# Mixture of eight experts, two per token, with Winograd block products

A Trainium2 kernel in Tile, and a series of changes to it. Each change is traced through the code, then its result is given.

The kernel routes 4096 tokens to two of eight experts, builds slot tables, and then runs each expert's two layers over gathered slots. `first_layers` and `second_layers` are generators that the main loop advances in turn. Between their stages `turn` pops deferred work from `background`, by the counts in `PACE`, and one entry from `fetches`. In `layer1` TensorE forms Winograd products of blocks in the four `ps_1` banks, most of them split again into sub-products. GpSimd builds the left sums in `wsum`, VectorE builds the right sub-sums in `right_sub` and adds PSUM terms into `beside`, and ScalarE applies bias and `Relu`. `second_layers` accumulates four groups per expert in `acc0` and `acc2`, then scatters weighted rows to `out`; the code runs in written order under `tc.manual_schedule()`, and recorded data dependencies order the engines.

## The inputs

The reference program's inputs, by name, type and shape:

~~~text
x: float32 [4, 1024, 512]
cond_256: float32 [4, 128]
L0_cond_q_right: float32 [4, 128]
L0_cond_spectral_gate: float32 [1, 1, 1, 128]
L0_ffn_gate_w: float32 [8, 512]
L0_ffn_fc1_w: float32 [8, 2048, 512]
L0_ffn_fc1_b: float32 [8, 1, 2048]
L0_ffn_fc2_w: float32 [8, 2048, 512]
L0_ffn_fc2_b: float32 [8, 1, 512]
~~~

## The kernel

This version passes the check below. Parts that the changes do not touch are left out, as marked.

~~~python
from contextlib import ExitStack
import concourse.bass as bass
import concourse.tile as tile
from concourse import mybir
from concourse.ap import dram_disjoint_views
from concourse.masks import make_identity, make_upper_triangular
from concourse._compat import with_exitstack
F32 = mybir.dt.float32
BF16 = mybir.dt.bfloat16
F16 = mybir.dt.float16
I32 = mybir.dt.int32
AF = mybir.ActivationFunctionType
ALU = mybir.AluOpType
AX = mybir.AxisListType
PSUM = bass.MemoryType.PSUM
P = 128
D = 512
NJ = 4
E = 8
K = 2
H = 2048
N = 4096
NT = N // P
CAP = K * (N // E)
NS = E * CAP // P
HALF = 512
PER = HALF // P
NG = 4
HG = H // NG
HB = HG // 2
NHC = H // P
DB = D // 2
EPS = 1e-8
CW = 32
QT = P // CW
SIGN_L = ((1, -1, -1, -1), (1, 1, -1, 1), (1, 1, 1, -1), (1, -1, 1, 1))
SIGN_R = ((1, 1, 1, 1), (-1, 1, -1, 1), (-1, 1, 1, -1), (-1, -1, 1, 1))
# ... lines 38 to 50 left out
):
    nc = tc.nc
    V = nc.vector
    const = ctx.enter_context(tc.tile_pool(name="const", bufs=1))
    wpool = ctx.enter_context(tc.tile_pool(name="wpool", bufs=2))
    wsum = ctx.enter_context(tc.tile_pool(name="wsum", bufs=1))
    dram = ctx.enter_context(tc.tile_pool(name="dram", bufs=1, space=bass.MemoryType.DRAM))
    choice = dram.tile([N, 4], F32, name="choice")
    q_sb = const.tile([P, 33 + NJ * E], F32, name="q_sb")
    gw_sb = q_sb[:, 33:].rearrange("p (i e) -> p i e", e=E)
    b1_sb = const.tile([P, E, NHC], F32, name="b1_sb")
    nc.sync.dma_start(q_sb, small)
    nc.scalar.dma_start(b1_sb, b1)
    ident = const.tile([P, P], F32, name="ident")
    picked = const.tile([P, NT, 4], F32, name="picked")
    M = const.tile([P, NJ, NJ], F32, name="M")
    slot_tok = const.tile([P, NS], I32, name="slot_tok")
    slot_add = const.tile([P, NS], I32, name="slot_add")
    slot_cho = const.tile([P, NS], I32, name="slot_cho")
    def load_w1(k):
        e, g = divmod(k, NG)
        w = wpool.tile([P, 2, 2, 2, HB], F32, tag="w1", name=f"w1_{k}")
        nc.sync.dma_start(w, w1[e, g])
        return w
    def load_w2(k):
        e, g = divmod(k, NG)
        w = wpool.tile([P, 2, 2, D], F32, tag="w2", name=f"w2_{k}")
        nc.sync.dma_start(
            w, w2[e, g * HG : (g + 1) * HG, :].rearrange("(a c p) d -> p a c d", p=P, c=2)
        )
        return w
    def sums(pool, tag, k, shape, b11, b12, b21, b22, minus=False):
        t = [pool.tile(shape, F32, tag=f"{tag}{i}", name=f"{tag}{i}_{k}") for i in range(4)]
        G = nc.gpsimd
        steps = [
            lambda: G.tensor_tensor(t[0], b12, b11, ALU.subtract),
            lambda: G.tensor_tensor(t[1], b22, t[0], ALU.subtract),
            lambda: G.tensor_tensor(t[2], *((b12, b22) if minus else (b22, b12)), ALU.subtract),
            lambda: G.tensor_tensor(t[3], b21, t[1], ALU.subtract),
        ]
        return [b11, b21, b22, t[3], t[0], t[1], t[2]], steps
    def left1(k, w):
        s = [wsum.tile([P, 2, HB], F32, tag=f"s{i}", name=f"s{i}_{k}") for i in range(4)]
        G = nc.gpsimd
        steps = [
            lambda: G.tensor_tensor(s[0], w[:, 1, 0], w[:, 1, 1], ALU.add),
            lambda: G.tensor_tensor(s[1], s[0], w[:, 0, 0], ALU.subtract),
            lambda: G.tensor_tensor(s[2], w[:, 0, 0], w[:, 1, 0], ALU.subtract),
            lambda: G.tensor_tensor(s[3], w[:, 0, 1], s[1], ALU.subtract),
        ]
        return [w[:, 0, 0], w[:, 0, 1], s[3], w[:, 1, 1], s[0], s[1], s[2]], steps
    HS = HALF // 2
    def left_sub(k, n, block):
        G = nc.gpsimd
        t = wsum.tile([P, 4, P], F32, tag=f"sub{n}", name=f"sub{n}_{k}")
        def b(m, c):
            return block[:, c, m * P : (m + 1) * P]
        steps = [
            lambda: G.tensor_tensor(t[:, 0], b(1, 0), b(1, 1), ALU.add),
            lambda: G.tensor_tensor(t[:, 1], t[:, 0], b(0, 0), ALU.subtract),
            lambda: G.tensor_tensor(t[:, 2], b(0, 0), b(1, 0), ALU.subtract),
            lambda: G.tensor_tensor(t[:, 3], b(0, 1), t[:, 1], ALU.subtract),
        ]
        return [b(0, 0), b(0, 1), t[:, 3], b(1, 1), t[:, 0], t[:, 1], t[:, 2]], steps
    def right_sub(pool, e, n, block):
        t = pool.tile([P, 4, HS], F32, tag=f"xsub{n}", name=f"xsub{n}_{e}")
        def b(c, h):
            return block[:, c, h * HS : (h + 1) * HS]
        steps = [
            lambda: V.tensor_tensor(t[:, 0], b(0, 1), b(0, 0), ALU.subtract),
            lambda: V.tensor_tensor(t[:, 1], b(1, 1), t[:, 0], ALU.subtract),
            lambda: V.tensor_tensor(t[:, 2], b(1, 1), b(0, 1), ALU.subtract),
            lambda: V.tensor_tensor(t[:, 3], b(1, 0), t[:, 1], ALU.subtract),
        ]
        return [b(0, 0), b(1, 0), b(1, 1), t[:, 3], t[:, 0], t[:, 1], t[:, 2]], steps
    def right2(k, w):
        return sums(
            wsum,
            "t",
            k,
            [P, 2, DB],
            w[:, 0, :, :DB],
            w[:, 0, :, DB:],
            w[:, 1, :, :DB],
            w[:, 1, :, DB:],
            minus=True,
        )
    KE = K * E
    TG = 16
    GROUPS = NT // TG
    TC = 8
    BIG = 1.5 * 2.0**23
    PT = CAP // P
    WIDE = 40.0
    with ExitStack() as rctx:
        rctx.enter_context(tc.manual_schedule())
        rp = rctx.enter_context(tc.tile_pool(name="rp", bufs=1))
        xp = rctx.enter_context(tc.tile_pool(name="xp", bufs=GROUPS * NJ))
        gp = rctx.enter_context(tc.tile_pool(name="gp", bufs=2))
        oh = rctx.enter_context(tc.tile_pool(name="oh", bufs=2))
        rps = rctx.enter_context(tc.tile_pool(name="rps", bufs=2, space=PSUM))
        tps = rctx.enter_context(tc.tile_pool(name="tps", bufs=1, space=PSUM))
        def bank(pool, tag, n=""):
            return pool.tile([P, 512], F32, tag=tag, name=f"{tag}{n}")
        xb = {}
        for g in range(GROUPS):
            for j in range(NJ):
                xb[g, j] = xp.tile([P, QT, TG * CW], F32, tag="xb", name=f"xb{g}_{j}")
                nc.sync.dma_start(xb[g, j], xt[g, j])
        w1_next, w2_next = load_w1(0), load_w2(0)
        sign = rp.tile([P, 2, NJ, NJ], F32, name="sign")
# ... lines 162 to 167 left out
        eps = rp.tile([P, 1], F32, name="eps")
        V.memset(eps, EPS)
        PK = 2
        Gw = rp.tile([P, PK, NJ, CW], F32, name="Gw")
        V.memset(Gw, 0.0)
        make_identity(nc, ident)
        upper = rp.tile([P, P], BF16, name="upper")
        make_upper_triangular(nc, upper, 1.0, diag=False)
        ones = rp.tile([P, P], BF16, name="ones")
        nc.gpsimd.memset(ones, 1.0)
        def iota(shape, pattern, base, mult, name):
            i = rp.tile(shape, I32, name=name + "_i")
            nc.gpsimd.iota(i, pattern=pattern, base=base, channel_multiplier=mult)
            return i
        MID = N // 2
        TILES = [P, E, PT]
# ... lines 184 to 195 left out
        SUM = 4
        PAD = TG - SUM
        cnt = [
            [rp.tile([P, PAD + TG + 1, KE], BF16, name=f"cnt{g}_{i}") for i in range(3)]
# ... lines 200 to 205 left out
        ss = rp.tile([P, 2], F32, name="ss")
        sq = rp.tile([P, 2, NJ], F32, name="sq")
        for s in range(2):
            nc.scalar.activation(sq[:, s], q4[:, s, 0, :], AF.Square, accum_out=ss[:, s : s + 1])
        rt = rp.tile([P, 2], F32, name="rt")
        nc.scalar.activation(rt, ss, AF.Sqrt, bias=eps)
        LR = rp.tile([P, 2, NJ, NJ], F32, name="LR")
        V.tensor_tensor(LR, q4, sign, ALU.mult)
        CUBE = [P, NJ, NJ, NJ]
        prod = rp.tile(CUBE, F32, name="prod")
# ... lines 216 to 222 left out
        GC = [P, NJ, E, NJ]
        gprod = rp.tile(GC, F32, name="gprod")
# ... lines 225 to 230 left out
        G = rp.tile([P, NJ, E], F32, name="G")
        V.tensor_reduce(G, gprod, AX.X, ALU.add)
        rr = rp.tile([P, 2], F32, name="rr")
        V.reciprocal(rr, rt)
        rt2 = rp.tile([P, 2], F32, name="rt2")
# ... lines 236 to 238 left out
        norm = rp.tile([P, 1], F32, name="norm")
# ... lines 240 to 243 left out
        rev = rp.tile([P, E], F32, name="rev")
        V.tensor_copy(rev, rev_i)
        mid = (P - 1) / 2
        lane = rp.tile([P, P, TC, K], F16, name="lane")
        tile_no = rp.tile([P, E, PT, TC, K], F16, name="tile_no")
        for k in range(K):
            lane_f = rp.tile([P, P], F32, name=f"lane_f{k}")
# ... lines 251 to 258 left out
            tile_f = rp.tile(TILES, F32, name=f"tile_f{k}")
# ... lines 260 to 266 left out
        tok_f = rp.tile([P, NT], F32, name="tok_f")
        V.tensor_copy(tok_f, tok_i)
        tok_no = rp.tile([P, NT, K], F16, name="tok_no")
        V.tensor_copy(tok_no, tok_f.unsqueeze(2).to_broadcast([P, NT, K]))
        place = rp.tile([P, PT], F32, name="place")
# ... lines 272 to 275 left out
        second = rp.tile([P, NT], F32, name="second")
        rank_first = rp.tile([P, NT, K], F32, name="rank_first")
        tok_ps = bank(tps, "tok_ps")[:, : K * NS].rearrange("p (k s) -> p k s", k=K)
        BK = TG // PK
# ... lines 280 to 293 left out
        def turned(g):
            t = gp.tile([P, BK, CW], F32, tag="lt", name=f"lts{g}")
            V.transpose(t.rearrange("p t w -> p (t w)"), lt_ps[g])
            lg[g] = t[:, :, : PK * E].rearrange("p b (s e) -> p s b e", s=PK)
        def choose(g):
            ts = slice(g * TG, (g + 1) * TG)
            mask = cnt[g][0][:, PAD : PAD + TG].rearrange("p t (k e) -> p t k e", k=K)
            def over_e(a):
                return a.unsqueeze(2).to_broadcast(T8)
            mx = gp.tile([P, TG], F32, tag="mx", name=f"mx{g}")
            V.tensor_reduce(mx.rearrange("p (s b) -> p s b", s=PK), lg[g], AX.X, ALU.max)
            d = gp.tile(T8, F32, tag="d", name=f"d{g}")
# ... lines 306 to 313 left out
            ex = gp.tile(T8, F32, tag="ex", name=f"ex{g}")
            nc.scalar.activation(ex, d, AF.Exp)
            q = gp.tile(T8, F32, tag="q", name=f"q{g}")
            V.scalar_tensor_tensor(q, d, 0.0, revb, ALU.is_equal, ALU.mult)
            for k in range(K):
# ... lines 319 to 321 left out
                if k == 0:
                    V.scalar_tensor_tensor(ex, mask[:, :, 0, :], -2.0, ex, ALU.mult, ALU.add)
                    V.tensor_reduce(second[:, ts], ex, AX.X, ALU.max)
                    q = gp.tile(T8, F32, tag="q", name=f"q1{g}")
# ... lines 326 to 352 left out
        def places(g):
            each = [P, TG, K]
            r = gp.tile([P, TG, KE], F32, tag="r", name=f"r{g}")
# ... lines 356 to 358 left out
            loc = gp.tile(each, F32, tag="loc", name=f"loc{g}")
            V.tensor_reduce(loc, r.rearrange("p t (k e) -> p t k e", k=K), AX.X, ALU.add)
            h = gp.tile(each, F32, tag="h", name=f"h{g}")
            V.tensor_scalar(h, loc, 1.0 / P, BIG, ALU.mult, ALU.add)
            V.tensor_scalar(h, h, BIG, None, ALU.subtract)
            lo = gp.tile(each, F16, tag="lo", name=f"lo{g}")
            hi = gp.tile(each, F16, tag="hi", name=f"hi{g}")
# ... lines 366 to 370 left out
        A, W = {}, {}
        def one_hots(g, c, hi, lo, parts=1, by_tile=True):
# ... lines 373 to 377 left out
            B = oh.tile(of_tile, F16, tag="B", name=f"B{g}_{c}")
            W[g, c] = oh.tile(of_tile, F16, tag="W", name=f"W{g}_{c}")
            A[g, c] = oh.tile([P, P, TC * K], F16, tag="A", name=f"A{g}_{c}")
# ... lines 381 to 399 left out
        def tokens(g, c):
            for t in range(TC):
                for k in range(K):
                    nc.tensor.matmul(
                        tok_ps[:, k, :],
                        lhsT=A[g, c][:, :, t * K + k],
                        rhs=W[g, c][:, :, t * K + k],
                        start=g == 0 and c == 0 and t == 0 and k == 0,
                        stop=g == GROUPS - 1 and c == TG // TC - 1 and t == TC - 1,
                        skip_group_check=True,
                    )
# ... lines 411 to 426 left out
        total = rp.tile([P, KE], F32, name="total")
# ... lines 428 to 431 left out
        SE = [P, E, PT]
        placed = place.unsqueeze(1).to_broadcast(SE)
        left = [rp.tile(SE, F32, name=f"left{k}") for k in range(K)]
        has = rp.tile([P, K, E, PT], F32, name="has")
        any_ = rp.tile(SE, F32, name="any")
        has0 = has[:, 0]
        def of_e(k):
            return total[:, k * E : (k + 1) * E].unsqueeze(2).to_broadcast(SE)
        Q = nc.gpsimd
        Q.tensor_tensor(left[0], of_e(0), placed, ALU.subtract)
        Q.tensor_scalar(has0, left[0], 0.5, None, ALU.is_ge)
        Q.tensor_scalar(has[:, 1], has0, -1.0, 1.0, ALU.mult, ALU.add)
        Q.tensor_tensor(left[1], of_e(1), placed, ALU.add)
        Q.tensor_scalar(left[1], left[1], CAP - 0.5, None, ALU.is_ge)
        Q.tensor_tensor(any_, has0, left[1], ALU.add)
        Q.tensor_scalar(any_, any_, 0.5, -float(N), ALU.is_ge, ALU.mult)
        at = places(last)
        one_hots(last, 0, *at, parts=2)
        tokens(last, 0)
        one_hots(last, 1, *at, parts=2, by_tile=False)
        tokens(last, 1)
        any_ = any_.rearrange("p e s -> p (e s)")
        tok = rp.tile([P, K, NS], F32, name="tok")
        V.tensor_tensor(tok, tok_ps, has.rearrange("p k e s -> p k (e s)"), ALU.mult)
        tokf = rp.tile([P, NS], F32, name="tokf")
# ... lines 457 to 459 left out
        den = rp.tile([P, NT], F32, name="den")
        V.tensor_scalar(den, second, 1.0, None, ALU.add)
        V.reciprocal(picked[:, :, 0], den)
        V.tensor_tensor(picked[:, :, 1], second, picked[:, :, 0], ALU.mult)
        V.tensor_copy(picked[:, :, 2:], rank_first)
        t = rp.tile([P, NS], F32, name="t")
        V.tensor_scalar(t, tokf, -(P - 1) / 2, 1.0 / P, ALU.add, ALU.mult)
        V.tensor_scalar(t, t, BIG, None, ALU.add)
        V.tensor_scalar(t, t, BIG, None, ALU.subtract)
        u = rp.tile([P, NS], F32, name="u")
        V.scalar_tensor_tensor(u, t, -float(P), tokf, ALU.mult, ALU.add)
        V.scalar_tensor_tensor(u, u, float(NT), t, ALU.mult, ALU.add)
        V.tensor_copy(slot_cho, u)
    hp = ctx.enter_context(tc.tile_pool(name="hp", bufs=1))
    vp = ctx.enter_context(tc.tile_pool(name="vp", bufs=1))
    xdp = ctx.enter_context(tc.tile_pool(name="xdp", bufs=2))
    xtp = ctx.enter_context(tc.tile_pool(name="xtp", bufs=1))
    xgp = ctx.enter_context(tc.tile_pool(name="xgp", bufs=1))
    op = ctx.enter_context(tc.tile_pool(name="op", bufs=1))
    ap = ctx.enter_context(tc.tile_pool(name="ap", bufs=1))
    sp = ctx.enter_context(tc.tile_pool(name="sp", bufs=2))
    ps_x = ctx.enter_context(tc.tile_pool(name="ps_x", bufs=1, space=PSUM))
    ps_1 = ctx.enter_context(tc.tile_pool(name="ps_1", bufs=4, space=PSUM))
    ps_2 = ctx.enter_context(tc.tile_pool(name="ps_2", bufs=3, space=PSUM))
    SLOTS = CAP // P
    LEFT, RIGHT = slice(0, DB), slice(DB, D)
    STORED = (0, 1, 4, 5, 2, 3, 6, 7)
    NK = E * NG
    LAG = 2
    slots_of = [xgp.tile([P, PER, D], F32, name=f"rows{half}") for half in range(2)]
    def gather(e, st, src, at):
        t = slots_of[at // PER][:, at % PER]
        s = e * SLOTS + st
        nc.gpsimd.indirect_dma_start(
            out=t,
            out_offset=None,
            in_=src,
            in_offset=bass.IndirectOffsetOnAxis(ap=slot_tok[:, s : s + 1], axis=0),
        )
        return t
    def bank1(name):
        return ps_1.tile([P, HALF], F32, tag="p1", name=name)
    beside = [hp.tile([P, 4, 2, HALF], F32, name=f"beside{i}") for i in range(2)]
    unused = [hp.tile([P, 2, HALF], F32, name=f"hidden{i}") for i in range(3)]
    stored, turned_of = {}, {}
    out_of = dram_disjoint_views(out, SLOTS)
    class Rows:
        def __init__(self, e):
            self.e = e
            self.c = sp.tile([P, SLOTS, 4], F32, tag="c", name=f"c_{e}")
            self.w = sp.tile([P, SLOTS], F32, tag="w", name=f"w_{e}")
            self.rows = [None] * SLOTS
        def gather_choice(self, st):
            s = self.e * SLOTS + st
            nc.gpsimd.indirect_dma_start(
                out=self.c[:, st, :],
                out_offset=None,
                in_=choice,
                in_offset=bass.IndirectOffsetOnAxis(ap=slot_cho[:, s : s + 1], axis=0),
            )
        def gather_rows(self, st):
            assert self.e == E - 1 or STORED.index(st) in turned_of[self.e + 1]
            self.rows[st] = gather(self.e, st, out, STORED.index(st))
        def weights(self):
            mine = sp.tile([P, SLOTS, K], F32, tag="mine", name=f"mine_{self.e}")
            V.tensor_scalar(mine, self.c[:, :, K:], float(E - self.e), None, ALU.is_equal)
            V.tensor_tensor(mine, mine, self.c[:, :, :K], ALU.mult)
            V.tensor_reduce(self.w, mine, AX.X, ALU.add)
        def weigh(self, st, acc, columns=slice(0, D)):
            r = self.rows[st][:, columns]
            V.scalar_tensor_tensor(r, acc, self.w[:, st : st + 1], r, ALU.mult, ALU.add)
        def scatter(self, st):
            s = self.e * SLOTS + st
            stored.setdefault(self.e, set()).add(st)
            nc.gpsimd.indirect_dma_start(
                out=out_of[st],
                out_offset=bass.IndirectOffsetOnAxis(ap=slot_add[:, s : s + 1], axis=0),
                in_=self.rows[st],
                in_offset=None,
                bounds_check=N - 1,
                oob_is_err=False,
            )
        def store(self, st, acc):
            if self.e == E - 1:
                self.weigh(st, acc)
                self.scatter(st)
                return
            nc.scalar.activation(acc, acc, AF.Copy, scale=self.w[:, st : st + 1])
            r = self.rows[st]
            nc.gpsimd.tensor_tensor(r, acc, r, ALU.add)
            self.scatter(st)
    class Slots:
        def __init__(self, e):
            self.e = e
            self.a = xdp.tile([P, NJ, HALF], F32, tag="xa", name=f"xa_{e}")
            self.c = xtp.tile([P, 2, HALF], F32, tag="xc", name=f"xc_{e}")
            self.b = xdp.tile([P, 2, HALF], F32, tag="xb", name=f"xb_{e}")
            self.rotated = 0
        def gather(self, half):
            for st in range(half * PER, (half + 1) * PER):
                gather(self.e, st, x, st)
        def gather_ahead(self, t, half, st):
            s = self.e * SLOTS + half * PER + st
            nc.gpsimd.indirect_dma_start(
                out=t,
                out_offset=None,
                in_=xq,
                in_offset=bass.IndirectOffsetOnAxis(ap=slot_tok[:, s : s + 1], axis=0),
            )
        def exchange(self, t, half, at, b):
            assert self.e == 1 or all(
                STORED[half * PER + st] in stored[self.e - 2] for st in range(at, at + t.shape[1])
            )
            for q in range(QT):
                nc.sync.dma_start(
                    slots_of[half][
                        q * CW : (q + 1) * CW, at : at + t.shape[1], b * P : (b + 1) * P
                    ],
                    t[b * CW : (b + 1) * CW, :, q * P : (q + 1) * P],
                )
        def arrive(self, half, part):
            n = PER if half == 0 else 2
            t = self.a if half == 0 else self.b
            at = part // 2 * n
            if part % 2 == 0:
                return [
                    lambda st=st: self.gather_ahead(t[:, st], half, at + st) for st in range(n)
                ]
            return [lambda b=b: self.exchange(t, half, at, b) for b in range(QT)]
        def turn_squares(self, half, j, t):
            V.transpose(
                t.rearrange("p (a w) -> p a w", w=CW),
                slots_of[half].rearrange("p s (q j w) -> p j (s q) w", q=QT, j=NJ)[:, j],
            )
            if j == NJ - 1:
                for st in range(PER):
                    turned_of.setdefault(self.e, set()).add(half * PER + st)
        def steps(self, half):
            bank = {}
            def squares(j):
                bank[j] = self.bank(half, j, ps_x, "xps")
                self.turn_squares(half, j, bank[j])
            for j in range(NJ):
                yield lambda j=j: squares(j)
                if j == 0:
                    yield lambda: [self.add(half, i, 0, bank[0]) for i in range(2)]
                    yield lambda: [self.add(half, i, 0, bank[0]) for i in range(2, NJ)]
                    continue
                for i in range(NJ):
                    yield lambda i=i, j=j: self.add(half, i, j, bank[j])
        def of(self, half, i):
            return self.a[:, i] if half == 0 else (self.c[:, i] if i < 2 else self.b[:, i - 2])
        def bank(self, half, j, pool, tag):
            return pool.tile([P, HALF], F32, tag=tag, name=f"xps_{self.e}_{half}_{j}")
        def transpose(self, half, j, st, t):
            nc.tensor.transpose(
                t[:, st * P : (st + 1) * P], slots_of[half][:, st, j * P : (j + 1) * P], ident
            )
        def add(self, half, i, j, t):
            self.rotated += i == NJ - 1
            self.weighted(self.of(half, i), i, j, t)
        def weighted(self, to, i, j, t):
            if j == 0:
                nc.scalar.activation(to, t, AF.Copy, scale=M[:, i, 0:1])
            else:
                V.scalar_tensor_tensor(to, t, M[:, i, j : j + 1], to, ALU.mult, ALU.add)
# ... lines 626 to 639 left out
    def turn(n=1):
        for _ in range(n):
            if background:
                background.pop(0)()
        if fetches:
            fetches.pop(0)()
    def product2(out, st0, factors, n, first, tiles=range(2)):
        for m in tiles:
            for c in range(2):
                nc.tensor.matmul(
                    out[m] if isinstance(out, list) else out[:, m],
                    lhsT=factors[0][n][:, c, (st0 + m) * P : (st0 + m + 1) * P],
                    rhs=factors[1][n][:, c, :],
                    start=first and c == 0 and (m == 0 or isinstance(out, list)),
                    stop=c == 1,
                    skip_group_check=True,
                )
        if st0 + 2 == PER and 1 in tiles and n in (2, 4, 5):
            unused.append(factors[0][n])
            if n == 2 and waiting:
                background.insert(0, waiting.pop())
    waiting = []
    def chain(k):
# ... lines 663 to 665 left out
        def last():
            hidden[k][2] = s4 = unused.pop(0)
            V.tensor_tensor(s4, h21, s2, ALU.subtract)
        background[:0] = [
            lambda: V.scalar_tensor_tensor(s1, r12, 0.0, h22, ALU.max, ALU.add),
            lambda: V.tensor_tensor(s2, s1, h11, ALU.subtract),
            lambda: V.scalar_tensor_tensor(r12, r12, 0.0, h11, ALU.max, ALU.subtract),
        ]
        (waiting if k else background).append(last)
    hidden = {}
    def relu(h):
        nc.scalar.activation(h, h, AF.Relu)
    def within(out, subs, n, i, first=False):
        nc.tensor.matmul(
            out,
            lhsT=subs[0][n][i],
            rhs=subs[1][n][i],
            start=first,
            stop=True,
            skip_group_check=True,
        )
    def layer1(k, factors, subs):
        e, g = divmod(k, NG)
        lo, hi = (b1_sb[:, e, g * 4 + 2 * a : g * 4 + 2 * a + 2] for a in range(2))
        h = beside[k % 2]
        h11, h22, h21, r12 = (h[:, i] for i in range(4))
        A, B = slice(0, HS), slice(HS, HALF)
        a = [bank1(f"a{m}_{k}") for m in range(2)]
        def half(out, m, n, first):
            for c in range(2):
                nc.tensor.matmul(
                    out,
                    lhsT=factors[0][n][:, c, m * P : (m + 1) * P],
                    rhs=factors[1][n][:, c, :],
                    start=first and c == 0,
                    stop=c == 1,
                    skip_group_check=True,
                )
        for m in range(2):
            half(a[m], m, 0, True)
            nc.scalar.activation(h11[:, m], a[m], AF.Identity, bias=lo[:, m : m + 1])
            yield
        for m in range(2):
            half(a[m], m, 5, False)
            nc.scalar.activation(r12[:, m], a[m], AF.Identity, bias=lo[:, m : m + 1])
            if m == 1:
                nc.scalar.activation(h21[:, m], a[m], AF.Identity, bias=hi[:, m : m + 1])
            yield
        def singles(bank, n, first=False):
            within(bank[:, A], subs, n, 1, first)
            within(bank[:, B], subs, n, 2)
        def both(bank, n, o, i, first=False):
            within(bank[:, A], subs, n, i, first)
            within(bank[:, B], subs, o, i)
        def add(two, m, half, bank):
            to = two[:, :, m, half]
            V.tensor_tensor(to, bank.rearrange("p (n s) -> p n s", n=2), to, ALU.add)
        def add_twice(two, bank):
            to = two[:, :, :, B]
            term = bank.rearrange("p (n s) -> p n s", n=2).unsqueeze(2).to_broadcast([P, 2, 2, HS])
            V.tensor_tensor(to, term, to, ALU.add)
        def add_to_both(two, m, half, term):
            to = two[:, :, m, half]
            V.tensor_tensor(to, term.unsqueeze(1).to_broadcast([P, 2, HS]), to, ALU.add)
        def add_pair(one, bank):
            V.tensor_tensor(one[:, 0], bank, one[:, 0], ALU.add)
        two = h[:, 0:3:2]
        t, u = bank1(f"t1_{k}"), bank1(f"u1_{k}")
        singles(a[0], 6)
        nc.scalar.activation(h21[:, 0], a[0], AF.Identity, bias=hi[:, 0:1])
        both(t, 1, 6, 0, True)
        add(two, 0, A, t)
        yield
        both(t, 1, 6, 5)
        add(two, 0, B, t)
        both(u, 1, 6, 4, True)
        add_twice(two, u)
        yield
        both(t, 1, 6, 6)
        add(two, 1, B, t)
        singles(u, 1, True)
        add_pair(h11, u)
        yield
        both(t, 1, 6, 3)
        add(two, 1, A, t)
        relu(h11)
        yield
        nc.scalar.activation(h22[:, 1], h21[:, 1], AF.Copy)
        two = h[:, 1:4:2]
        b, t4 = bank1(f"b_{k}"), bank1(f"t4_{k}")
        singles(b, 4, True)
        V.tensor_tensor(h22[:, 0], b, h21[:, 0], ALU.add)
        within(t4[:, A], subs, 4, 0, True)
        add_to_both(two, 0, A, t4[:, A])
        yield
        within(t4[:, A], subs, 4, 5)
        within(t4[:, B], subs, 4, 4)
        add_to_both(two, 0, B, t4[:, A])
        to = two[:, :, :, B]
        term = t4[:, B].unsqueeze(1).unsqueeze(1).to_broadcast([P, 2, 2, HS])
        V.tensor_tensor(to, term, to, ALU.add)
        yield
        three = h[:, 2:4]
        t, u = bank1(f"t3_{k}"), bank1(f"u3_{k}")
        singles(b, 2)
        within(t4[:, A], subs, 4, 6)
        add_to_both(two, 1, B, t4[:, A])
        both(t, 3, 2, 0, True)
        add_pair(r12, b)
        add(three, 0, A, t)
        yield
        within(t4[:, A], subs, 4, 3)
        add_to_both(two, 1, A, t4[:, A])
        relu(h22)
        both(t, 3, 2, 5)
        add(three, 0, B, t)
        both(u, 3, 2, 4, True)
        add_twice(three, u)
        yield
        both(t, 3, 2, 6)
        add(three, 1, B, t)
        singles(u, 3, True)
        add_pair(h21, u)
        yield
        both(t, 3, 2, 3)
        add(three, 1, A, t)
        relu(h21)
        chain(k)
        yield
    PAIRS = (slice(0, 2 * P), slice(2 * P, 4 * P))
    def layer1_plain(k, w, x):
        e, g = divmod(k, NG)
        lo, hi = (b1_sb[:, e, g * 4 + 2 * a : g * 4 + 2 * a + 2] for a in range(2))
        h11, h22, h21, r12 = (beside[k % 2][:, i] for i in range(4))
        for half in range(2):
            to = ((h11, lo, AF.Relu), (h21, hi, AF.Relu)) if half == 0 else (
                (h22, hi, AF.Relu), (r12, lo, AF.Identity))
            blocks = (0, 1) if half == 0 else (1, 0)
            ps = [[bank1(f"p{half}{n}{m}_{k}") for m in range(2)] for n in range(2)]
            read = None
            parts = PAIRS if half == 0 else (slice(0, HALF),)
            for at, i in ((at, i) for at in parts for i in range(NJ)):
                done = i == NJ - 1 and at.stop == HALF
                for n, block in enumerate(blocks):
                    for m in range(2):
                        nc.tensor.matmul(
                            ps[n][m][:, at],
                            lhsT=w[:, block, i // 2, i % 2, m * P : (m + 1) * P],
                            rhs=x.of(half, i)[:, at],
                            start=i == 0 and at.start == 0,
                            stop=i == NJ - 1,
                            skip_group_check=True,
                        )
                        if read:
                            read()
                            read = None
                        if done:
                            h, bias, func = to[n]
                            read = lambda h=h[:, m], ps=ps[n][m], func=func, b=bias[:, m : m + 1]: (
                                nc.scalar.activation(h, ps, func, bias=b)
                            )
                if done:
                    read()
                if half == 1 and done:
                    chain(k)
                if len(parts) == 1 or i % 2:
                    yield
    def first_layers():
# ... lines 834 to 837 left out
        def banks(half):
            return [xs.bank(half, j, *((ps_x, "xps") if j == 3 else (ps_2, "p2"))) for j in range(NJ)]
        def rotated(half):
            t = banks(half)
            for st in range(PER):
                for j in range(NJ):
                    xs.transpose(half, j, st, t[j])
            for i in range(NJ):
                for j in range(NJ):
                    xs.add(half, i, j, t[j])
# ... lines 848 to 869 left out
        TURN_OF_SUM = {8: 2, 11: 0, 12: 1, 13: 3}
        nxt = None
        ARRIVE = (
# ... lines 873 to 889 left out
        for k in range(NK):
            e, g = divmod(k, NG)
            if k + 1 < NK:
                w1_t = load_w1(k + 1)
                if k == 0:
                    loaded[1] = load_w2(1)
                w1_of[k + 1] = w1_t
                left_n, steps = left1(k + 1, w1_t)
            else:
                left_n, steps = None, []
            if g == 0 and e + 1 < E:
                nxt = Slots(e + 1)
            fill_n = []
            if g == NG - 1 and e + 1 < E:
                xf_n, fill_n = nxt.factors()
            if k == 0:
                rights[0], more = right2(0, w2_next)
                lefts[1], first_sub = left_sub(1, 1, w1_t[:, 0, 1])
                lefts[6], second_sub = left_sub(1, 6, left_n[6])
                for f in [*more, *steps, *first_sub, *second_sub]:
                    f()
            ahead = {i: [] for i in range(14)}
            def later(steps, turns):
                for f, i in zip(steps, turns):
                    ahead[i].append(f)
            if k:
                for n, block, turns in (
                    (4, left_f[4], (2, 2, 3, 3)),
                    (2, left_f[2], (4, 4, 5, 5)),
                    (3, w1_of[k][:, 1, 1], (6, 6, 7, 7)),
                ):
                    lefts[n], more = left_sub(k, n, block)
                    later(more, turns)
                if k == 1 or g == 0:
                    for n, turns in (
                        (6, (2, 2, 3, 3)),
                        (4, (3, 4, 4, 5)),
                        (2, (2, 4, 7, 10)),
                        (3, (3, 5, 8, 10)),
                    ):
                        right_subs[n], more = right_sub(xtp, e, n, xf[n])
                        later(more, turns)
                if k == 1:
                    right_subs[1], more = right_sub(xtp, e, 1, xf[1])
                    later(more, (0, 0, 1, 1))
                units = layer1(k, (left_f, xf), (dict(lefts), right_subs))
            else:
                units = layer1_plain(k, w1_next, xs)
            for i, _ in enumerate(units):
                now[:] = k, i
                if k > 1 and i == 3:
                    loaded[k] = load_w2(k)
                if k:
                    if i == 8 and k + 1 < NK:
                        for n, block, turns in (
                            (1, w1_of[k + 1][:, 0, 1], (8, 8, 9, 9)),
                            (6, left_n[6], (9, 10, 10, 11)),
                        ):
                            lefts[n], more = left_sub(k + 1, n, block)
                            later(more, turns)
                        if g == NG - 1:
                            right_subs[1], more = right_sub(xtp, e + 1, 1, xf_n[1])
                            later(more, (10, 12, 12, 13))
                    for f in ahead[i]:
                        f()
                if k == 0 and i == 2:
                    rotated(1)
                    for f in fill:
                        f()
                if k == 0 and i == 1:
                    nc.scalar.dma_start(choice.rearrange("(p t) c -> p t c", p=P), picked)
                    nc.scalar.dma_start(*(a.rearrange("(b r) d -> r b d", r=PT) for a in (out, x)))
                if e + 1 < E:
                    for part in ARRIVE[e > 0].get((g, i), ()):
                        fetches.extend(nxt.arrive(*part))
                    if (g, i) in (((1, 7), (2, 6)) if e else ((1, 11), (2, 6))):
                        background.extend(nxt.steps(g - 1))
                if k and left_n and i in TURN_OF_SUM:
                    steps[TURN_OF_SUM[i]]()
                if k and fill_n and i >= 10:
                    assert nxt.rotated == 2 * NJ
                    fill_n.pop(0)()
                yield
            left_f = left_n
            if g == NG - 1 and e + 1 < E:
                xf = xf_n
    loaded = {}
    rights = {}
    biases = {}
    def load_b2(e):
        b2_sb = op.tile([P, D], F32, tag="b2", name=f"b2_{e}")
        nc.gpsimd.dma_start(b2_sb, b2[e : e + 1, :].to_broadcast([P, D]))
        biases[e] = b2_sb.unsqueeze(1).to_broadcast([P, 4, D])
    def second_layers():
        accs, rows = {}, {}
        def banks(name, separate):
            if separate:
                return [bank1(f"{name}_{m}")[:, :DB] for m in range(2)]
            return ps_2.tile([P, 2, DB], F32, tag="p2", name=name)
        def add(to, a, b):
            if isinstance(a, list):
                for m in range(2):
                    V.tensor_tensor(to[:, m], a[m], b[:, m], ALU.add)
            else:
                V.tensor_tensor(to, a, b, ALU.add)
        def start(k, st0):
            e, g = divmod(k, NG)
            before = biases[e] if g == 0 else accs[st0]
            a = banks(f"a2_{k}_{st0}", (k, st0) == units[-1])
            v1 = vp.tile([P, 2, DB], F32, tag="v", name=f"v1_{k}_{st0}")
            product2(a, st0, (hidden[k], rights[k]), 0, True)
            add(v1, a, before[:, :2, :DB])
            return a, v1
        units = [(k, st0) for k in range(NK) for st0 in range(0, PER, 2)]
        a, v1 = start(0, 0)
        yield
        for n, (k, st0) in enumerate(units):
            e, g = divmod(k, NG)
            if g == 0:
                before = biases[e]
                acc = accs[st0] = ap.tile([P, 4, D], F32, tag=f"acc{st0}", name=f"acc{st0}_{e}")
            else:
                before = acc = accs[st0]
            factors = (hidden[k], rights[k])
            if g == 2 and st0 == 0:
                r = rows[e] = Rows(e)
                fetches.extend(lambda st=st, r=r: r.gather_choice(st) for st in range(SLOTS))
            if g == (NG - 1 if e + 1 < E else 2) and st0 == 0:
                fetches.extend(lambda st=st, r=rows[e]: r.gather_rows(st) for st in STORED)
            if g == NG - 1 and st0 == 0:
                background.append(rows[e].weights)
                if e + 1 < E:
                    fetches.append(lambda e=e: load_b2(e + 1))
            top, low = slice(0, 2), slice(2, 4)
            o11, o12 = acc[:, top, :DB], acc[:, top, DB:]
            o21, o22 = acc[:, low, :DB], acc[:, low, DB:]
            i12, i21, i22 = before[:, top, DB:], before[:, low, :DB], before[:, low, DB:]
            b = ps_2.tile([P, 2, DB], F32, tag="p2", name=f"b2_{k}_{st0}")
            product2(b, st0, factors, 1, True)
            V.tensor_tensor(o11, b, v1, ALU.add)
            yield
            product2(a, st0, factors, 5, False)
            add(o12, a, i12)
            yield
            tiles = STORED[2 * st0 : 2 * st0 + 4]
            last = n + 1 == len(units)
            if last:
                while background or fetches:
                    turn()
                r = rows[e]
                for m in range(2):
                    r.weigh(tiles[m], o11[:, m], LEFT)
                    r.weigh(tiles[m], o12[:, m], RIGHT)
                    r.weigh(tiles[2 + m], i21[:, m], LEFT)
                b = banks("b_last", True)
                product2(b, st0, factors, 4, True)
                add(o22, b, i22)
                product2(a, st0, factors, 6, False)
                add(o22, a, o22)
                for m in range(2):
# ... lines 1050 to 1054 left out
                for m in range(2):
                    product2(a, st0, factors, 3, False, (m,))
                    r.weigh(tiles[2 + m], a[m], LEFT)
                    r.scatter(tiles[2 + m])
                return
            product2(b, st0, factors, 4, True)
            yield
            product2(a, st0, factors, 6, False)
            V.tensor_tensor(o22, a, i22, ALU.add)
            V.tensor_tensor(o22, b, o22, ALU.add)
            yield
            last_of_group = st0 + 2 == PER
            if last_of_group and k + 1 < NK:
                rights[k + 1], more = right2(k + 1, loaded[k + 1])
            ahead = start(*units[n + 1])
            yield
            product2(a, st0, factors, 3, False)
            V.tensor_tensor(o21, a, i21, ALU.add)
            if last_of_group and k + 1 < NK:
                for f in more[:3]:
                    f()
            yield
            product2(b, st0, factors, 2, False)
            V.tensor_tensor(o12, b, o12, ALU.add)
            if last_of_group and k + 1 < NK:
                more[3]()
            if g == NG - 1:
                for i, st in enumerate(tiles):
                    background.append(
                        lambda st=st, r=rows[e], a=acc[:, i, :]: r.store(st, a)
                    )
            yield
            a, v1 = ahead
    PACE = (
        [(1, 1)] * 2 + [(1, 1)] * 4 + [(0, 0)] + [(0, 1)] * 5 + [(1, 1), (0, 0)],
        [(1, 1)] * 4 + [(1, 2), (0, 2), (0, 0), (0, 1), (0, 1), (0, 0), (1, 1), (0, 0), (1, 1), (0, 0)],
        [(1, 1)] * 2 + [(2, 1)] * 2 + [(1, 2), (1, 1), (0, 0), (0, 1), (0, 1), (0, 0), (1, 1), (0, 0), (1, 1), (0, 0)],
        [(1, 1)] * 6 + [(0, 0)] + [(0, 1)] * 4 + [(1, 2), (1, 2), (1, 1)],
    )
    with tc.manual_schedule():
        first, second = first_layers(), second_layers()
        for _ in range(2 * NJ + LAG):
            next(first)
            turn()
        going = True
        while going:
            going = False
            for n, gen in enumerate((first, second)):
                if next(gen, "end") != "end":
                    going = True
                k, i = now
                turn(1 if k in (0, NK - 1) else PACE[3 if k == 1 else min(k % NG, 2)][i][n])
        while background:
            turn()
def kernel(**inputs):
# ... lines 1110 to 1136 left out
    for name, v in laid.items():
        v = np.ascontiguousarray(v)
        arrays[f"in_{name}_dram"] = v
        args.append(
            nc.dram_tensor(
# ... lines 1142 to 1144 left out
    args.append(nc.dram_tensor("out_0_dram", (N, D), F32, kind="ExternalOutput").ap())
# ... lines 1146 to 1150 left out
~~~

## The check

Each version is built for the chip and then run in the instruction-level simulator with its race detector on. The run must end, and the outputs must be finite and agree with the reference within bounds. A version can fail by a data race (a PSUM bank conflict among them), a semaphore race, a deadlock, NaN or inf, wrong values, a read of memory that it has not written, or a refusal by the build. The simulator fills memory that was never written with NaN and refuses most reads of bytes that still belong to an earlier tile. Tile gives a tile its slot at its first write; tiles of one tag take their slots in the order in which the code first writes them, while other ready work may be reordered; a deadlock over slots is found when the kernel is built.

## Change 1, to the kernel above

~~~diff
--- before.py
+++ after.py
@@ -100,9 +100,9 @@
         ]
         return [w[:, 0, 0], w[:, 0, 1], s[3], w[:, 1, 1], s[0], s[1], s[2]], steps
     HS = HALF // 2
-    def left_sub(k, n, block):
+    def left_sub(k, n, block, tag=None):
         G = nc.gpsimd
-        t = wsum.tile([P, 4, P], F32, tag=f"sub{n}", name=f"sub{n}_{k}")
+        t = wsum.tile([P, 4, P], F32, tag=f"sub{tag or n}", name=f"sub{n}_{k}")
         def b(m, c):
             return block[:, c, m * P : (m + 1) * P]
         steps = [
@@ -471,7 +471,6 @@
         V.scalar_tensor_tensor(u, u, float(NT), t, ALU.mult, ALU.add)
         V.tensor_copy(slot_cho, u)
     hp = ctx.enter_context(tc.tile_pool(name="hp", bufs=1))
-    vp = ctx.enter_context(tc.tile_pool(name="vp", bufs=1))
     xdp = ctx.enter_context(tc.tile_pool(name="xdp", bufs=2))
     xtp = ctx.enter_context(tc.tile_pool(name="xtp", bufs=1))
     xgp = ctx.enter_context(tc.tile_pool(name="xgp", bufs=1))
@@ -913,26 +912,29 @@
                 for f, i in zip(steps, turns):
                     ahead[i].append(f)
             if k:
+                lefts[5], more = left_sub(k, 5, left_f[5], 4)
+                later(more, (0, 0, 1, 1))
                 for n, block, turns in (
-                    (4, left_f[4], (2, 2, 3, 3)),
-                    (2, left_f[2], (4, 4, 5, 5)),
-                    (3, w1_of[k][:, 1, 1], (6, 6, 7, 7)),
+                    (2, left_f[2], (2, 3, 4, 4)),
+                    (3, w1_of[k][:, 1, 1], (4, 5, 5, 6)),
                 ):
                     lefts[n], more = left_sub(k, n, block)
                     later(more, turns)
                 if k == 1 or g == 0:
                     for n, turns in (
-                        (6, (2, 2, 3, 3)),
-                        (4, (3, 4, 4, 5)),
-                        (2, (2, 4, 7, 10)),
-                        (3, (3, 5, 8, 10)),
+                        (5, (1, 2, 3, 4)),
+                        (6, (2, 3, 4, 5)),
+                        (4, (5, 6, 7, 9)),
+                        (2, (6, 7, 10, 11)),
+                        (3, (7, 10, 11, 12)),
                     ):
                         right_subs[n], more = right_sub(xtp, e, n, xf[n])
                         later(more, turns)
                 if k == 1:
                     right_subs[1], more = right_sub(xtp, e, 1, xf[1])
                     later(more, (0, 0, 1, 1))
-                units = layer1(k, (left_f, xf), (dict(lefts), right_subs))
+                its = dict(lefts)
+                units = layer1(k, (left_f, xf), (its, right_subs))
             else:
                 units = layer1_plain(k, w1_next, xs)
             for i, _ in enumerate(units):
@@ -950,6 +952,9 @@
                         if g == NG - 1:
                             right_subs[1], more = right_sub(xtp, e + 1, 1, xf_n[1])
                             later(more, (10, 12, 12, 13))
+                    if i == 6:
+                        its[4], more = left_sub(k, 4, left_f[4])
+                        later(more, (6, 6, 7, 7))
                     for f in ahead[i]:
                         f()
                 if k == 0 and i == 2:
@@ -994,9 +999,13 @@
                 V.tensor_tensor(to, a, b, ALU.add)
         def start(k, st0):
             e, g = divmod(k, NG)
-            before = biases[e] if g == 0 else accs[st0]
+            if g == 0:
+                before = biases[e]
+                accs[st0] = ap.tile([P, 4, D], F32, tag=f"acc{st0}", name=f"acc{st0}_{e}")
+            else:
+                before = accs[st0]
             a = banks(f"a2_{k}_{st0}", (k, st0) == units[-1])
-            v1 = vp.tile([P, 2, DB], F32, tag="v", name=f"v1_{k}_{st0}")
+            v1 = accs[st0][:, :2, :DB]
             product2(a, st0, (hidden[k], rights[k]), 0, True)
             add(v1, a, before[:, :2, :DB])
             return a, v1
@@ -1005,11 +1014,8 @@
         yield
         for n, (k, st0) in enumerate(units):
             e, g = divmod(k, NG)
-            if g == 0:
-                before = biases[e]
-                acc = accs[st0] = ap.tile([P, 4, D], F32, tag=f"acc{st0}", name=f"acc{st0}_{e}")
-            else:
-                before = acc = accs[st0]
+            acc = accs[st0]
+            before = biases[e] if g == 0 else acc
             factors = (hidden[k], rights[k])
             if g == 2 and st0 == 0:
                 r = rows[e] = Rows(e)
~~~

The change builds sub-factors for block 5, the left ones in the `sub4` tag, moves block 4's left ones to `i == 6`, retimes the others, and keeps `v1` in the accumulator, which `start` now allocates. Two things are to be checked: whether every `store` reading an expert's old `acc0` or `acc2` is issued before `start` writes the new tile, and whether `its[4]` is complete before `layer1` reads it.

`layer1_plain` yields 8 times and `first` is advanced `2 * NJ + LAG` = 10 times beforehand, so stage s (from 0) of a group runs beside `i` = s + 3 of the next group. The `nxt.steps` entries leave by `i` = 8 of group 3: 44 pops (expert 0: 46) for 36 of them and eight from `chain`. An old expert's four `acc0` stores are queued at `i` = 9 under `PACE[0]`. Fourteen pops have by then taken three `chain` entries, `last` and `weights`. One pop each at 9, 10 and 11 and two at 12 take the stores, and `start` writes the new tile at the next `i` = 0. The `acc2` stores queue at `i` = 2 under `PACE[1]` behind `last`; eight pops precede `start` at `i` = 7 and five are needed. Every old read is issued first.

`its[4]` is set at `i == 6`, ahead of `for f in ahead[i]`, with steps after units 6, 6, 7 and 7. Its first reader is `singles(b, 4, True)` in unit 8, and `layer1` holds the same dict. Block 5's tile had its last access at turn 1, so the one `sub4` slot is free.

Verdict: it passes the check.

Result: the version passed the check.

## Change 2, on top of change 1

~~~diff
--- before.py
+++ after.py
@@ -703,11 +703,8 @@
         for m in range(2):
             half(a[m], m, 0, True)
             nc.scalar.activation(h11[:, m], a[m], AF.Identity, bias=lo[:, m : m + 1])
-            yield
-        for m in range(2):
-            half(a[m], m, 5, False)
-            nc.scalar.activation(r12[:, m], a[m], AF.Identity, bias=lo[:, m : m + 1])
             if m == 1:
+                nc.scalar.activation(r12[:, m], a[m], AF.Identity, bias=lo[:, m : m + 1])
                 nc.scalar.activation(h21[:, m], a[m], AF.Identity, bias=hi[:, m : m + 1])
             yield
         def singles(bank, n, first=False):
@@ -726,20 +723,39 @@
         def add_to_both(two, m, half, term):
             to = two[:, :, m, half]
             V.tensor_tensor(to, term.unsqueeze(1).to_broadcast([P, 2, HS]), to, ALU.add)
+        def add_twice_to_both(two, term):
+            to = two[:, :, :, B]
+            term = term.unsqueeze(1).unsqueeze(1).to_broadcast([P, 2, 2, HS])
+            V.tensor_tensor(to, term, to, ALU.add)
         def add_pair(one, bank):
             V.tensor_tensor(one[:, 0], bank, one[:, 0], ALU.add)
-        two = h[:, 0:3:2]
-        t, u = bank1(f"t1_{k}"), bank1(f"u1_{k}")
+        two, three = h[:, 0:3:2], h[:, 2:4]
+        t5 = bank1(f"t5_{k}")
+        singles(a[0], 5)
+        nc.scalar.activation(r12[:, 0], a[0], AF.Identity, bias=lo[:, 0:1])
+        within(t5[:, A], subs, 5, 0, True)
+        yield
         singles(a[0], 6)
         nc.scalar.activation(h21[:, 0], a[0], AF.Identity, bias=hi[:, 0:1])
+        within(t5[:, B], subs, 5, 4)
+        add_to_both(three, 0, A, t5[:, A])
+        yield
+        t, u = bank1(f"t1_{k}"), bank1(f"u1_{k}")
+        within(t5[:, A], subs, 5, 5)
+        add_to_both(three, 0, B, t5[:, A])
+        add_twice_to_both(three, t5[:, B])
         both(t, 1, 6, 0, True)
         add(two, 0, A, t)
         yield
+        within(t5[:, A], subs, 5, 6)
+        add_to_both(three, 1, B, t5[:, A])
         both(t, 1, 6, 5)
         add(two, 0, B, t)
         both(u, 1, 6, 4, True)
         add_twice(two, u)
         yield
+        within(t5[:, A], subs, 5, 3)
+        add_to_both(three, 1, A, t5[:, A])
         both(t, 1, 6, 6)
         add(two, 1, B, t)
         singles(u, 1, True)
@@ -760,11 +776,8 @@
         within(t4[:, A], subs, 4, 5)
         within(t4[:, B], subs, 4, 4)
         add_to_both(two, 0, B, t4[:, A])
-        to = two[:, :, :, B]
-        term = t4[:, B].unsqueeze(1).unsqueeze(1).to_broadcast([P, 2, 2, HS])
-        V.tensor_tensor(to, term, to, ALU.add)
-        yield
-        three = h[:, 2:4]
+        add_twice_to_both(two, t4[:, B])
+        yield
         t, u = bank1(f"t3_{k}"), bank1(f"u3_{k}")
         singles(b, 2)
         within(t4[:, A], subs, 4, 6)
@@ -913,10 +926,10 @@
                     ahead[i].append(f)
             if k:
                 lefts[5], more = left_sub(k, 5, left_f[5], 4)
-                later(more, (0, 0, 1, 1))
+                later(more, (0, 1, 2, 3))
                 for n, block, turns in (
-                    (2, left_f[2], (2, 3, 4, 4)),
-                    (3, w1_of[k][:, 1, 1], (4, 5, 5, 6)),
+                    (2, left_f[2], (4, 4, 5, 5)),
+                    (3, w1_of[k][:, 1, 1], (6, 6, 7, 7)),
                 ):
                     lefts[n], more = left_sub(k, n, block)
                     later(more, turns)
@@ -954,7 +967,7 @@
                             later(more, (10, 12, 12, 13))
                     if i == 6:
                         its[4], more = left_sub(k, 4, left_f[4])
-                        later(more, (6, 6, 7, 7))
+                        later(more, (7, 7, 8, 9))
                     for f in ahead[i]:
                         f()
                 if k == 0 and i == 2:
~~~

The change computes product 5 of `layer1` through a second level of sub-products in `t5`, and spreads the `left_sub` steps of blocks 5, 2, 3 and 4 over later turns. Two things are to be checked: whether the `ps_1` buffers suffice for `a`, `t5`, `t` and `u`, and whether each `left_sub` entry of blocks 5 and 4 is written before the `singles` or `within` that reads it.

`ps_1` has four buffers. `a[1]` is last touched at `i` = 1 and `a[0]` at `i` = 3, by the `h21[:, 0]` activation. `t` is first written at `i` = 4, `u` at `i` = 5, and `t5` is last read at `i` = 6. No unit needs more than three of them together, so the banks suffice.

`for i, _ in enumerate(units)` issues unit `i` before the body runs `ahead[i]`. Block 5's steps now sit at turns (0, 1, 2, 3), so `t[:, 3]` is written after unit 3. Unit 2 holds `singles(a[0], 5)`, whose second product is `within(bank[:, B], subs, n, 2)`, and entry 2 of the left list is `t[:, 3]`. At `k` = 1 this tile is the first of tag `sub4`, so that quarter has never been written. The matmul precedes the writer in the program, so no dependency makes it wait.

Block 4 has the same fault: `t[:, 3]` comes after unit 9, but `singles(b, 4, True)` reads it in unit 8. Unit 2 is met first. A chip would multiply stale bytes.

Verdict: it reads memory that it has not written, or goes out of bounds.

Result: the version read memory that it had not written, or went out of bounds.

~~~text
RuntimeError: Attempt to read data for sbuf tensor sub5_1_801 (id: 143) accessed memory that's uninitialized
~~~

## Change 3, on top of change 1

~~~diff
--- before.py
+++ after.py
@@ -471,6 +471,7 @@
         V.scalar_tensor_tensor(u, u, float(NT), t, ALU.mult, ALU.add)
         V.tensor_copy(slot_cho, u)
     hp = ctx.enter_context(tc.tile_pool(name="hp", bufs=1))
+    vp = ctx.enter_context(tc.tile_pool(name="vp", bufs=1))
     xdp = ctx.enter_context(tc.tile_pool(name="xdp", bufs=2))
     xtp = ctx.enter_context(tc.tile_pool(name="xtp", bufs=1))
     xgp = ctx.enter_context(tc.tile_pool(name="xgp", bufs=1))
@@ -703,11 +704,8 @@
         for m in range(2):
             half(a[m], m, 0, True)
             nc.scalar.activation(h11[:, m], a[m], AF.Identity, bias=lo[:, m : m + 1])
-            yield
-        for m in range(2):
-            half(a[m], m, 5, False)
-            nc.scalar.activation(r12[:, m], a[m], AF.Identity, bias=lo[:, m : m + 1])
             if m == 1:
+                nc.scalar.activation(r12[:, m], a[m], AF.Identity, bias=lo[:, m : m + 1])
                 nc.scalar.activation(h21[:, m], a[m], AF.Identity, bias=hi[:, m : m + 1])
             yield
         def singles(bank, n, first=False):
@@ -726,20 +724,39 @@
         def add_to_both(two, m, half, term):
             to = two[:, :, m, half]
             V.tensor_tensor(to, term.unsqueeze(1).to_broadcast([P, 2, HS]), to, ALU.add)
+        def add_twice_to_both(two, term):
+            to = two[:, :, :, B]
+            term = term.unsqueeze(1).unsqueeze(1).to_broadcast([P, 2, 2, HS])
+            V.tensor_tensor(to, term, to, ALU.add)
         def add_pair(one, bank):
             V.tensor_tensor(one[:, 0], bank, one[:, 0], ALU.add)
-        two = h[:, 0:3:2]
-        t, u = bank1(f"t1_{k}"), bank1(f"u1_{k}")
+        two, three = h[:, 0:3:2], h[:, 2:4]
+        t5 = bank1(f"t5_{k}")
+        singles(a[0], 5)
+        nc.scalar.activation(r12[:, 0], a[0], AF.Identity, bias=lo[:, 0:1])
+        within(t5[:, A], subs, 5, 0, True)
+        yield
         singles(a[0], 6)
         nc.scalar.activation(h21[:, 0], a[0], AF.Identity, bias=hi[:, 0:1])
+        within(t5[:, B], subs, 5, 4)
+        add_to_both(three, 0, A, t5[:, A])
+        yield
+        t, u = bank1(f"t1_{k}"), bank1(f"u1_{k}")
+        within(t5[:, A], subs, 5, 5)
+        add_to_both(three, 0, B, t5[:, A])
+        add_twice_to_both(three, t5[:, B])
         both(t, 1, 6, 0, True)
         add(two, 0, A, t)
         yield
+        within(t5[:, A], subs, 5, 6)
+        add_to_both(three, 1, B, t5[:, A])
         both(t, 1, 6, 5)
         add(two, 0, B, t)
         both(u, 1, 6, 4, True)
         add_twice(two, u)
         yield
+        within(t5[:, A], subs, 5, 3)
+        add_to_both(three, 1, A, t5[:, A])
         both(t, 1, 6, 6)
         add(two, 1, B, t)
         singles(u, 1, True)
@@ -760,11 +777,8 @@
         within(t4[:, A], subs, 4, 5)
         within(t4[:, B], subs, 4, 4)
         add_to_both(two, 0, B, t4[:, A])
-        to = two[:, :, :, B]
-        term = t4[:, B].unsqueeze(1).unsqueeze(1).to_broadcast([P, 2, 2, HS])
-        V.tensor_tensor(to, term, to, ALU.add)
-        yield
-        three = h[:, 2:4]
+        add_twice_to_both(two, t4[:, B])
+        yield
         t, u = bank1(f"t3_{k}"), bank1(f"u3_{k}")
         singles(b, 2)
         within(t4[:, A], subs, 4, 6)
~~~

The change computes product 5 of `layer1` through a second level of sub-products in `t5`, leaving the sub-factor turns alone, and declares the `vp` pool again. Two things are to be checked: whether block 5's left and right sub-factors are written before their reads and `sub4` is rewritten only afterwards, and whether each part of product 5 reaches `h21` and `r12` exactly once.

Block 5's left steps run after units 0, 0, 1 and 1. Unit 2 reads left `t[:, 3]` in `singles(a[0], 5)`; units 3, 4 and 5 read left `t[:, 0]`, `t[:, 1]` and `t[:, 2]`. The right steps run after units 1, 2, 3 and 4, and units 3, 4, 5 and 6 read them in that order. Unit 6's `within(t5[:, A], subs, 5, 3)` takes its left block straight from `left_f[5]`. `its[4]` first writes `sub4` at turn 6, when unit 5 already holds the last read of block 5's tile.

`a[0]` takes sub-products 1 and 2 before `r12[:, 0]` and `h21[:, 0]` are copied from it. The `start` of sub-product 0 clears the whole bank's written bits (the Trainium skill, "PSUM — Partial Sum Buffer"), so sub-product 4 overwrites in `B`. `t5[:, A]` then carries 0, 0+5, 0+5+6 and 0+5+6+3, added once each to (m 0, `A`), (0, `B`), (1, `B`) and (1, `A`) of `three`; `t5[:, B]` is added once to both `B` parts. `vp` supplies no tile.

Verdict: it passes the check.

Result: the version passed the check.

## Change 4, on top of change 3

~~~diff
--- before.py
+++ after.py
@@ -471,7 +471,6 @@
         V.scalar_tensor_tensor(u, u, float(NT), t, ALU.mult, ALU.add)
         V.tensor_copy(slot_cho, u)
     hp = ctx.enter_context(tc.tile_pool(name="hp", bufs=1))
-    vp = ctx.enter_context(tc.tile_pool(name="vp", bufs=1))
     xdp = ctx.enter_context(tc.tile_pool(name="xdp", bufs=2))
     xtp = ctx.enter_context(tc.tile_pool(name="xtp", bufs=1))
     xgp = ctx.enter_context(tc.tile_pool(name="xgp", bufs=1))
@@ -936,10 +935,10 @@
                     later(more, turns)
                 if k == 1 or g == 0:
                     for n, turns in (
-                        (5, (1, 2, 3, 4)),
-                        (6, (2, 3, 4, 5)),
-                        (4, (5, 6, 7, 9)),
-                        (2, (6, 7, 10, 11)),
+                        (5, (0, 1, 2, 3)),
+                        (6, (2, 3, 5, 5)),
+                        (4, (5, 7, 7, 8)),
+                        (2, (8, 10, 10, 11)),
                         (3, (7, 10, 11, 12)),
                     ):
                         right_subs[n], more = right_sub(xtp, e, n, xf[n])
@@ -981,7 +980,7 @@
                 if e + 1 < E:
                     for part in ARRIVE[e > 0].get((g, i), ()):
                         fetches.extend(nxt.arrive(*part))
-                    if (g, i) in (((1, 7), (2, 6)) if e else ((1, 11), (2, 6))):
+                    if (g, i) in (((1, 5), (2, 2)) if e else ((1, 11), (2, 2))):
                         background.extend(nxt.steps(g - 1))
                 if k and left_n and i in TURN_OF_SUM:
                     steps[TURN_OF_SUM[i]]()
@@ -1028,8 +1027,11 @@
         yield
         for n, (k, st0) in enumerate(units):
             e, g = divmod(k, NG)
-            acc = accs[st0]
-            before = biases[e] if g == 0 else acc
+            if g == 0:
+                before = biases[e]
+                acc = accs[st0] = ap.tile([P, 4, D], F32, tag=f"acc{st0}", name=f"acc{st0}_{e}")
+            else:
+                before = acc = accs[st0]
             factors = (hidden[k], rights[k])
             if g == 2 and st0 == 0:
                 r = rows[e] = Rows(e)
~~~

The change drops the `vp` pool, retimes `right_sub` steps, queues `nxt.steps` earlier, and allocates `acc` in the `second_layers` loop at `g == 0`, besides the allocation in `start`. Two things are to be checked: whether every `exchange` is issued before the `turn_squares` that reads its rows, and whether `v1`'s tile and the loop's `acc` can both be live under one `acc{st0}` tag.

`nxt.steps` is first queued at `(1, 11)`. `layer1_plain` yields 8 times, so `first` needs at least 20 advances to reach it. The loop of `second_layers` is entered on its second advance, when `first` has had 12. The order of `exchange` and `turn_squares` therefore lies behind the second place.

`start(0, 0)` has `g == 0`, allocates a tile of tag `acc0` and writes `v1` into it. Pool `ap` has `bufs=1`, so the slot count is used up. The loop then allocates another `acc0` tile, first written by `V.tensor_tensor(o11, b, v1, ALU.add)`. That instruction needs the slot for `o11`, but the slot is released only after `v1` is last read, which this same instruction does. One slot, two live tiles: it never starts.

VectorE is strict FIFO (the Trainium skill, "PSUM — Partial Sum Buffer"). The unit 4 addition from `t5[:, A]` stands behind it, so unit 5's `within(t5[:, A], subs, 5, 6)` cannot overwrite that bank. It also reads block 5's `t[:, 2]`, so that tile keeps the single `sub4` slot, and the `left_sub` tile for `its[4]` waits too.

Verdict: it deadlocks.

Result: the version deadlocked.

~~~text
DeadlockException: Deadlock detected!
Tile sub4_1_937 (needed by I-939, InstTensorTensor from kernel.py::109) is waiting for a slot of tag 'sub4' of pool 'wsum' (bufs=1); all of that tag's slots are held by sub5_1_801.
Tile acc0_0_875 (needed by I-881, InstTensorTensor from kernel.py::1051) is waiting for a slot of tag 'acc0' of pool 'ap' (bufs=1); all of that tag's slots are held by acc0_0_852.
If the tiles on a line above must be live at the same time, raise bufs= for their tag or give some of them another tag.
  line 1168, in kernel: with tile.TileContext(nc) as tc:
~~~

## Change 5, on top of change 3

~~~diff
--- before.py
+++ after.py
@@ -471,7 +471,6 @@
         V.scalar_tensor_tensor(u, u, float(NT), t, ALU.mult, ALU.add)
         V.tensor_copy(slot_cho, u)
     hp = ctx.enter_context(tc.tile_pool(name="hp", bufs=1))
-    vp = ctx.enter_context(tc.tile_pool(name="vp", bufs=1))
     xdp = ctx.enter_context(tc.tile_pool(name="xdp", bufs=2))
     xtp = ctx.enter_context(tc.tile_pool(name="xtp", bufs=1))
     xgp = ctx.enter_context(tc.tile_pool(name="xgp", bufs=1))
@@ -755,8 +754,6 @@
         both(u, 1, 6, 4, True)
         add_twice(two, u)
         yield
-        within(t5[:, A], subs, 5, 3)
-        add_to_both(three, 1, A, t5[:, A])
         both(t, 1, 6, 6)
         add(two, 1, B, t)
         singles(u, 1, True)
@@ -777,8 +774,11 @@
         within(t4[:, A], subs, 4, 5)
         within(t4[:, B], subs, 4, 4)
         add_to_both(two, 0, B, t4[:, A])
-        add_twice_to_both(two, t4[:, B])
-        yield
+        to = two[:, :, :, B]
+        term = t4[:, B].unsqueeze(1).unsqueeze(1).to_broadcast([P, 2, 2, HS])
+        V.tensor_tensor(to, term, to, ALU.add)
+        yield
+        three = h[:, 2:4]
         t, u = bank1(f"t3_{k}"), bank1(f"u3_{k}")
         singles(b, 2)
         within(t4[:, A], subs, 4, 6)
~~~

The change drops the `vp` pool, removes the `within(t5[:, A], subs, 5, 3)` product with its `add_to_both`, and writes one `add_twice_to_both` call out inline. Two things are to be checked: whether `h21[:, 1]` and `r12[:, 1]` receive every term of product 5 in columns `A`, and whether the inline addition updates the same parts of `two` from `t4[:, B]`.

At `i` = 1 `r12[:, 1]` and `h21[:, 1]` are copied from `a[1]`, which holds only product 0; `half(a[m], m, 5, False)` no longer exists. Product 5 must reach them from `t5`. The remaining additions from `t5` to `three` are (m 0, `A`), (0, `B`), (1, `B`) and `add_twice_to_both`, which covers `B` only. The removed `add_to_both(three, 1, A, t5[:, A])` was the one `t5` addition to m 1 in columns `A`, carrying sub-products 0, 5, 6 and 3. So 128 hidden rows by 256 slots of `h21` and of `r12` lack product 5 altogether. `nc.scalar.activation(h22[:, 1], h21[:, 1], AF.Copy)` carries the gap into `h22`, and `relu` and `chain` pass it to the second layer. This happens for every `k` from 1 to 31, and a missing summand is far beyond rounding.

The inline lines rebuild `to = two[:, :, :, B]` and the same broadcast of `t4[:, B]`, with `two` being `h[:, 1:4:2]` as in the helper's call. That place is unchanged, and no tile was drawn from `vp`.

Verdict: it gives wrong values.

Result: the version gave wrong values.

~~~text
output 0 (4, 1024, 512): relative error 9.279e-02 (under 2e-2 is asked for); farthest at (2, 292, 303): 1.893399953842163 for 1.1894021034240723
~~~

## Change 6, to the kernel above

~~~diff
--- before.py
+++ after.py
@@ -931,8 +931,9 @@
                         later(more, turns)
                 if k == 1:
                     right_subs[1], more = right_sub(xtp, e, 1, xf[1])
-                    later(more, (0, 0, 1, 1))
-                units = layer1(k, (left_f, xf), (dict(lefts), right_subs))
+                    later(more, (2, 3, 4, 5))
+                its = dict(lefts)
+                units = layer1(k, (left_f, xf), (its, right_subs))
             else:
                 units = layer1_plain(k, w1_next, xs)
             for i, _ in enumerate(units):
@@ -947,9 +948,12 @@
                         ):
                             lefts[n], more = left_sub(k + 1, n, block)
                             later(more, turns)
-                        if g == NG - 1:
-                            right_subs[1], more = right_sub(xtp, e + 1, 1, xf_n[1])
-                            later(more, (10, 12, 12, 13))
+                    if i == 9 and k + 1 < NK and g == NG - 1:
+                        right_subs[1], more = right_sub(xtp, e + 1, 1, xf_n[1])
+                        later(more, (11, 12, 12, 13))
+                    if i == 5:
+                        its[4], more = left_sub(k, 4, left_f[4])
+                        later(more, (5, 5, 6, 6))
                     for f in ahead[i]:
                         f()
                 if k == 0 and i == 2:
@@ -958,6 +962,7 @@
                         f()
                 if k == 0 and i == 1:
                     nc.scalar.dma_start(choice.rearrange("(p t) c -> p t c", p=P), picked)
+                if k == 1 and i == 13:
                     nc.scalar.dma_start(*(a.rearrange("(b r) d -> r b d", r=PT) for a in (out, x)))
                 if e + 1 < E:
                     for part in ARRIVE[e > 0].get((g, i), ()):
~~~

The change delays the `right_sub` steps of block 1, builds `its[4]` by another `left_sub` call at `i == 5`, and moves the copy of `x` into `out` to `k == 1`, `i == 13`. Two things are to be checked: whether that copy precedes every `gather_rows` and `scatter` on `out`, and whether the two `sub4` tiles of one `k` can follow each other in a single slot.

The copy of `x` into `out` is now issued at `k` = 1, `i` = 13; `layer1_plain` gives 8 units and `layer1` 14, so that is 22 units into the experts. `gather_rows` first enters `fetches` in the iteration for (3, 0) of `second_layers`, after one opening step and three groups of 14 stages. `first` has by then had 10 + 44 = 54 advances. `scatter` is first reached through `store`, queued later in that group. Every access to `out` thus follows the copy in the program and depends on it.

`lefts[4]` writes its `sub4` tile at turns 2, 2, 3 and 3. At `i == 5` `its[4]` is replaced, and `layer1` first reads block 4 in unit 8, so only that tile's own steps touch it, ending at turn 3. The second tile is written at turns 5, 5, 6 and 6 and last read by `within(t4[:, A], subs, 4, 6)` in unit 10, before the next `k`. One slot suffices.

At `k` = 1 right block 1, written at turns 2, 3, 4 and 5, is read in units 5, 5, 6 and 7. A later expert's is written at turns 11 to 13 of the group before, after the old tile's last read in unit 7.

Verdict: it passes the check.

Result: the version passed the check.
